# A change to a kernel

A Trainium2 kernel in Tile. Each change is traced through the code before it is run; then its result is given, and at the end why.

## The inputs

From the reference program:

~~~python
kernel_name = 'mk_macaron_d1_jaxref_r8_9a9d88'
~~~

The reference program's inputs, by name, type and shape:

~~~text
L0_attn_X: float32 [16, 256, 256]
L0_attn_Wq: float32 [256, 512]
L0_attn_Wk: float32 [256, 256]
L0_attn_Wv: float32 [256, 256]
L0_attn_Wo: float32 [512, 256]
L0_ffn_w_norm: float32 [256]
L0_ffn_w_router: float32 [256, 32]
L0_ffn_w_gate: float32 [32, 256, 176]
L0_ffn_w_up: float32 [32, 256, 176]
L0_ffn_w_down: float32 [32, 176, 256]
L0_ffn_sw_gate: float32 [256, 704]
L0_ffn_sw_up: float32 [256, 704]
L0_ffn_sw_down: float32 [704, 256]
L0_ffn_w_shared_gate: float32 [256, 1]
~~~

## The kernel

This version passes the check below.

~~~python
from contextlib import ExitStack
import numpy as np
import concourse.bass as bass
import concourse.tile as tile
from concourse import mybir
from concourse._compat import with_exitstack
F32 = mybir.dt.float32
BF16 = mybir.dt.bfloat16
I32 = mybir.dt.int32
AF = mybir.ActivationFunctionType
ALU = mybir.AluOpType
AX = mybir.AxisListType
PSUM = bass.MemoryType.PSUM
DRAM = bass.MemoryType.DRAM
P = 128
NB, T, C = 16, 256, 256
NTOK = NB * T
NT = NTOK // P
GT = 4
NG = NT // GT
GW = GT * P
NH, NKV, HD = 16, 8, 32
E, TOPK, F = 32, 4, 176
FR = 64
FE = F - FR
FS = 704
FC = [(0, 128), (128, 128), (256, 128), (384, 128), (512, 128), (640, FR)]
CAP = 128
LN_EPS = 1e-5
RMS_EPS = 1e-6
SOFTCAP = 50.0
QK_SCALE = 256.0 ** -0.5
TINY = float(np.finfo(np.float32).tiny)
XW = C + E
ET = mybir.EngineType
ROUTE_FILL, SLOT_FILL, FIRST_FILL, EXPERT_FILL, SUM_FILL, PROJECT_FILL = 3.0, 1.7, 6.0, (2.15, 2.3), 17.0, 1.5
LAST_FILL = 8.0
MASK_FILL, ROW_FILL = 4.0, 3.2
WARM = (9, 3)
AHEAD = 3
SPARE = (0.0, 0.0, 2.0, 3.0)
LAST = 4 * (NG - 1)
PROJECT_PIECES = ((2, 1), (0, 2), (2, 1), (0, 0))
_COLS = {}
_n = 0
for _name, _w in [("ident", P), ("cos", T), ("sin", T), ("triu", P), ("iota", CAP),
                  ("ustrict", P), ("last", P), ("block", P // NT), ("slot", 1), ("spare", 1), ("base", 1)]:
    _COLS[_name] = (_n, _w)
    _n += _w
NCONST = _n
def _constants():
    k = np.zeros((P, NCONST), np.float32)
    def put(name, value):
        o, w = _COLS[name]
        k[: value.shape[0], o : o + w] = value
    put("ident", np.eye(P))
    inv = (1.0 / np.float32(10000.0) ** (np.arange(0, HD, 2).astype(np.float32) / np.float32(HD))).astype(np.float32)
    freqs = np.arange(T, dtype=np.float32)[:, None] * inv[None, :]
    emb = np.concatenate([freqs, freqs], -1)
    put("cos", np.tile(np.cos(emb).T, (P // HD, 1)))
    sign = np.where(np.arange(HD) < HD // 2, -1.0, 1.0)
    put("sin", np.tile(np.sin(emb).T * sign[:, None], (P // HD, 1)))
    put("triu", np.triu(np.ones((P, P))))
    put("iota", np.tile(np.arange(CAP) + 0.5, (P, 1)))
    p = np.arange(P)[:, None]
    blocks = np.kron(np.eye(P // NT), np.ones((NT, NT)))
    put("ustrict", blocks * np.triu(np.ones((P, P)), 1))
    put("last", np.tile(p % NT == NT - 1, (1, P)))
    put("block", p // NT == np.arange(P // NT))
    put("slot", p + 0.5)
    put("spare", p + NTOK - P)
    put("base", p % NT * P)
    return k
@with_exitstack
def macaron_kernel(ctx: ExitStack, tc: tile.TileContext, X, Wq, Wk, Wv, Wo, w_norm, w_router, w_gate, w_up,
                   w_down, sw_gate, sw_up, sw_down, w_shared_gate, consts, out):
    nc = tc.nc
    xf = X.rearrange("b t c -> (b t) c")
    of = out.rearrange("b t c -> (b t) c")
    ctx.enter_context(tc.manual_schedule(engines={ET.PE}))
    cpool = ctx.enter_context(tc.tile_pool(name="consts", bufs=1))
    dram = ctx.enter_context(tc.tile_pool(name="dram", bufs=1, space=DRAM))
    stat = ctx.enter_context(tc.tile_pool(name="stat", bufs=3))
    rows = ctx.enter_context(tc.tile_pool(name="rows", bufs=2))
    big = ctx.enter_context(tc.tile_pool(name="big", bufs=2, space=PSUM))
    ps1 = ctx.enter_context(tc.tile_pool(name="ps1", bufs=2, space=PSUM))
    kc = cpool.tile([P, NCONST], F32, name="kc")
    x = cpool.tile([P, NT, C], F32, name="x")
    def load_x(g, parts=1):
        for i in range(g * GT, (g + 1) * GT, GT // parts):
            j = i + GT // parts
            nc.sync.dma_start(x[:, i:j, :], xf[i * P : j * P, :].rearrange("(t p) c -> p t c", p=P))
    load_x(0, 2)
    nc.sync.dma_start(kc[:, 0:P], consts[:, 0:P])
    def const(name, parts=P):
        o, w = _COLS[name]
        return kc[:parts, o : o + w]
    ident = const("ident")
    cosb = const("cos").unsqueeze(1).to_broadcast([P, 2, T])
    sinb = const("sin").unsqueeze(1).to_broadcast([P, 2, T])
    slot = const("slot")
    zero = cpool.tile([P, XW], F32, name="zero")
    nc.gpsimd.memset(zero, 0.0)
    power = cpool.tile([P, GT], F32, name="power")
    nc.gpsimd.memset(power, -0.5)
    wnorm = cpool.tile([P, 2], F32, name="wnorm")
    nc.sync.dma_start(wnorm, w_norm.rearrange("(c p) -> p c", p=P))
    wr = cpool.tile([P, 2, E + 1], F32, name="wr")
    nc.sync.dma_start(wr[:, :, 0:E], w_router.rearrange("(c p) e -> p c e", p=P))
    nc.sync.dma_start(wr[:, :, E : E + 1], w_shared_gate.rearrange("(c p) e -> p c e", p=P))
    sw = cpool.tile([P, 2, 2 * FS], F32, name="sw")
    swv = [w.rearrange("(c p) f -> p c f", p=P) for w in (sw_gate, sw_up)]
    f0 = FC[-1][0]
    for s in range(2):
        nc.sync.dma_start(sw[:, :, s * f0 : (s + 1) * f0], swv[s][:, :, 0:f0])
        nc.sync.dma_start(sw[:, :, 2 * f0 + s * FR : 2 * f0 + (s + 1) * FR], swv[s][:, :, f0:FS])
    load_x(1)
    swd = cpool.tile([P, len(FC), C], F32, name="swd")
    nc.sync.dma_start(swd[:, 0:5, :], sw_down[0:640, :].rearrange("(c p) d -> p c d", p=P))
    nc.gpsimd.memset(swd[FR:P, 5, :], 0.0)
    nc.sync.dma_start(swd[0:FR, 5, :], sw_down[640:FS, :])
    for g in range(2, NG):
        load_x(g)
    nc.sync.dma_start(kc[:, P:], consts[:, P:])
    triu = cpool.tile([P, P], BF16, name="triu")
    nc.vector.tensor_copy(triu, const("triu"))
    wq = cpool.tile([P, 2, 2, 2, P], F32, name="wq")
    wk = cpool.tile([P, 2, C], F32, name="wk")
    wv = cpool.tile([P, 2, C], F32, name="wv")
    wo = cpool.tile([P, 2, 2, C], F32, name="wo")
    def load_attention():
        for c in range(2):
            for m in range(2):
                for s in range(2):
                    tc.keep_in_program_order(nc.sync.dma_start(
                        wq[:, c, m, s].rearrange("p (i d) -> p i d", d=HD),
                        Wq[c * P : (c + 1) * P, m * 256 : (m + 1) * 256]
                        .rearrange("p (i s d) -> p s i d", s=2, d=HD)[:, s],
                    ))
        for w, given in ((wk, Wk), (wv, Wv)):
            tc.keep_in_program_order(nc.sync.dma_start(w, given.rearrange("(c p) d -> p c d", p=P)))
        for m in range(2):
            for i in range(4):
                tc.keep_in_program_order(nc.sync.dma_start(
                    wo[HD * i : HD * (i + 1), m],
                    Wo.rearrange("(m i s d) c -> m i d s c", m=2, i=4, s=2)[m, i],
                ))
    ones = cpool.tile([P, HD], F32, name="ones")
    nc.gpsimd.memset(ones, 1.0)
    def warm(count):
        pw = ps1.tile([P, C], F32, tag="aux", name="pw")
        for _ in range(count):
            nc.tensor.matmul(pw, lhsT=zero[:, 0:P], rhs=zero[:, 0:C], start=True, stop=True)
    warm(WARM[0])
    xnT = cpool.tile([P, 2, NTOK], F32, name="xnT")
    mask = cpool.tile([P, E, NT], BF16, name="mask")
    gate = cpool.tile([P, NT], F32, name="gate")
    xtab, acc = [], []
    for n in range(2):
        xt_ = dram.tile([NTOK + CAP, XW], F32, name=f"xtab{n}")
        nc.sync.dma_start(xt_[NTOK:, :], zero)
        xtab.append(xt_)
        acc.append(dram.tile([NTOK + CAP, C], F32, name=f"acc{n}"))
    def clear(n):
        r = (NTOK + CAP) // P
        tc.keep_in_program_order(
            nc.sync.dma_start(
                acc[n].rearrange("(p r) d -> p r d", r=r), zero[:, 0:C].unsqueeze(1).to_broadcast([P, r, C])
            )
        )
    def moments(g):
        mv = stat.tile([P, GT, 2], F32, name="mv", bufs=5)
        for t in range(GT):
            st = stat.tile([P, 6], F32, name="st")
            nc.vector.bn_stats(st, x[:, g * GT + t, :])
            nc.vector.bn_aggr(mv[:, t, :], st)
        return mv
    def root(name, mv, scale, add):
        s = stat.tile([P, GT], F32, name=name, bufs=5)
        nc.gpsimd.tensor_scalar(s, mv[:, :, 1], scale, add, ALU.mult, ALU.add)
        nc.gpsimd.tensor_tensor(s, s, power, ALU.pow)
        return s
    def route(n, g, rows):
        mv = moments(g)
        s2 = root("s2", mv, 1.0 + RMS_EPS, RMS_EPS * LN_EPS)
        s1 = root("s1", mv, 1.0, LN_EPS)
        xa = stat.tile([P, GT], F32, name="xa", bufs=5)
        nc.gpsimd.tensor_scalar(xa, s1, 0.5, 1.0, ALU.mult, ALU.add)
        xb = stat.tile([P, GT], F32, name="xb", bufs=5)
        nc.gpsimd.tensor_mul(xb, s1, mv[:, :, 0])
        nc.gpsimd.tensor_scalar_mul(xb, xb, -0.5)
        yield 0.0
        xr = rows.tile([P, GT, XW], F32, name="xr", bufs=2 if n else 3)
        for t in range(GT):
            i = g * GT + t
            nc.vector.tensor_scalar(
                xr[:, t, 0:C], x[:, i, :], mv[:, t, 0:1], s2[:, t : t + 1], ALU.subtract, ALU.mult
            )
        yield 0.0
        def mixed():
            for t in range(GT):
                i = g * GT + t
                nc.scalar.activation(
                    x[:, i, :], x[:, i, :], AF.Identity, bias=xb[:, t : t + 1], scale=xa[:, t : t + 1]
                )
        for h in range(GT // 2):
            pt = ps1.tile([P, 2, 2, P], F32, tag="mm", name="pt")
            for j in range(2):
                t = 2 * h + j
                for c in range(2):
                    nc.tensor.transpose(pt[:, c, j, :], xr[:, t, c * P : (c + 1) * P], ident)
            i0 = (g * GT + 2 * h) * P
            for c in range(2):
                nc.scalar.activation(
                    xnT[:, c, i0 : i0 + 2 * P], pt[:, c].rearrange("p j t -> p (j t)"), AF.Identity,
                    scale=wnorm[:, c : c + 1],
                )
            yield 0.5
            if h == 0:
                if n or g:
                    mixed()
                yield 0.0
        pl = ps1.tile([P, GT, E + 1], F32, tag="mm", name="pl")
        for t in range(GT):
            i = g * GT + t
            for c in range(2):
                nc.tensor.matmul(
                    pl[:, t, :], lhsT=xnT[:, c, i * P : (i + 1) * P], rhs=wr[:, c, :], start=(c == 0), stop=(c == 1)
                )
        lg = stat.tile([P, GT, E + 1], F32, name="lg", bufs=2)
        nc.vector.tensor_copy(lg, pl)
        nc.vector.tensor_copy(gate[:, g * GT : (g + 1) * GT], lg[:, :, E])
        mx = stat.tile([P, GT, 1], F32, name="mx")
        nc.vector.tensor_reduce(mx[:, :, 0], lg[:, :, 0:E], AX.X, ALU.max)
        ex = stat.tile([P, GT, E], F32, name="ex", bufs=2)
        nc.vector.tensor_sub(ex, lg[:, :, 0:E], mx.to_broadcast([P, GT, E]))
        yield 1.9
        nc.scalar.activation(ex, ex, AF.Exp)
        if n == 0 and g == 0:
            mixed()
        yield 0.0
        tot = stat.tile([P, GT, 1], F32, name="tot")
        nc.vector.tensor_reduce(tot[:, :, 0], ex, AX.X, ALU.add)
        nc.vector.reciprocal(tot, tot)
        pr = stat.tile([P, GT, E + 4], F32, name="pr", bufs=1)
        nc.vector.memset(pr[:, :, E : E + 4], -1.0)
        nc.vector.tensor_mul(ex, ex, tot.to_broadcast([P, GT, E]))
        nc.vector.scalar_tensor_tensor(pr[:, :, 0:E], ex, TINY, ex, ALU.is_ge, ALU.mult)
        nc.gpsimd.tensor_copy(xr[:, :, C:XW], pr[:, :, 0:E])
        nc.sync.dma_start(xtab[n][g * GW : (g + 1) * GW, :].rearrange("(t p) c -> p t c", p=P), xr)
        top = stat.tile([P, GT, 8], F32, name="top")
        hit = stat.tile([P, GT, E + 4], F32, name="hit", bufs=1)
        for t in range(GT):
            nc.vector.max(top[:, t, :], pr[:, t, 0:E])
        nc.vector.memset(top[:, :, TOPK:8], -1.0)
        for t in range(GT):
            nc.vector.match_replace(hit[:, t, :], top[:, t, :], pr[:, t, :], 2.0)
        nc.vector.tensor_single_scalar(
            mask[:, :, g * GT : (g + 1) * GT], hit[:, :, 0:E].rearrange("p t e -> p e t"), 1.5, ALU.is_gt
        )
        yield 0.0
    def slots(pool, idx, q):
        EG, NI = 8, P // NT
        NB_ = EG // NI
        iota = const("iota").unsqueeze(1).to_broadcast([P, NB_, CAP])
        block = [slice(NT * i, NT * (i + 1)) for i in range(NI)]
        pc = ps1.tile([P, NB_, P], F32, tag="mm", name="pc")
        for h in range(NB_):
            for i in range(NI):
                nc.tensor.matmul(
                    pc[block[i], h, :], lhsT=mask[:, q * EG + NI * h + i, :], rhs=triu, start=True, stop=True
                )
        cum = pool.tile([P, NB_, P + 1], F32, name="cum")
        nc.scalar.copy(cum[:, :, 0:P], pc)
        nc.vector.tensor_copy(cum[:, :, P : P + 1], const("base").unsqueeze(1).to_broadcast([P, NB_, 1]))
        cnt = pool.tile([P, NB_], F32, name="cnt")
        nc.vector.tensor_copy(cnt, cum[:, :, P - 1])
        yield 0.3
        px = ps1.tile([P, NB_], F32, tag="aux", name="px")
        nc.tensor.matmul(px, lhsT=const("ustrict"), rhs=cnt, start=True, stop=True)
        lo = pool.tile([P, NB_, 1], F32, name="lo")
        nc.vector.tensor_copy(lo[:, :, 0], px)
        hi = pool.tile([P, NB_, 1], F32, name="hi")
        nc.vector.tensor_add(hi[:, :, 0], lo[:, :, 0], cnt)
        hib = pool.tile([P, NB_, NI], F32, name="hib")
        nc.vector.tensor_mul(
            hib, hi.to_broadcast([P, NB_, NI]), const("block").unsqueeze(1).to_broadcast([P, NB_, NI])
        )
        yield 0.2
        pn = ps1.tile([P, EG], F32, tag="aux", name="pn")
        nc.tensor.matmul(pn, lhsT=const("last"), rhs=hib.rearrange("p h i -> p (h i)"), start=True, stop=True)
        empty = pool.tile([P, EG], F32, name="empty")
        nc.vector.tensor_scalar(empty, pn, slot, const("spare"), ALU.is_le, ALU.mult)
        sel = pool.tile([P, NB_, CAP], F32, name="sel")
        nc.vector.tensor_tensor(sel, iota, lo.to_broadcast([P, NB_, CAP]), ALU.is_ge)
        past = pool.tile([P, NB_, CAP], F32, name="past")
        nc.vector.tensor_tensor(past, iota, hi.to_broadcast([P, NB_, CAP]), ALU.is_ge)
        nc.gpsimd.tensor_sub(sel, sel, past)
        nc.vector.tensor_add(cum[:, :, 0:P], cum[:, :, 0:P], lo.to_broadcast([P, NB_, P]))
        yield 0.2
        row = pool.tile([P, NB_, NI], F32, name="row")
        for i0 in range(0, NI, 2):
            pa = [ps1.tile([P, NB_, P + 1], F32, tag="aux", name="pa") for _ in range(2)]
            for h in range(NB_):
                for j in range(2):
                    r = block[i0 + j]
                    nc.tensor.matmul(pa[j][:, h, :], lhsT=sel[r, h, :], rhs=cum[r, h, :], start=True, stop=True)
            for j in range(2):
                at = row[:, :, i0 + j]
                le = pool.tile([P, NB_, P], F32, name="le")
                nc.vector.tensor_single_scalar(le, pa[j][:, :, 0:P], slot, ALU.is_le)
                nc.vector.tensor_reduce(at, le, AX.X, ALU.add)
                nc.vector.tensor_add(at, at, pa[j][:, :, P])
            if i0 + 2 == NI:
                nc.vector.tensor_add(idx[:, q * EG : (q + 1) * EG], row.rearrange("p h i -> p (h i)"), empty)
            yield 0.5
    def shared(pool, g, last, paired, wide):
        sg = stat.tile([P, GT], F32, name="sg")
        nc.scalar.activation(sg, gate[:, g * GT : (g + 1) * GT], AF.Tanh, scale=0.5)
        nc.vector.tensor_scalar(sg, sg, 1.0, 0.125, ALU.add, ALU.mult)
        act = pool.tile([P, len(FC), GW], F32, name="act")
        cols = slice(g * GW, (g + 1) * GW)
        rest = len(FC) - 1
        for k in range(rest + 1) if paired is None else [rest, *range(rest)]:
            f0, fw = FC[k]
            pg = big.tile([P, 2, GW], F32, tag="big", name="pg")
            at = [f0, FC[-1][0] + f0] if fw == P else [2 * f0]
            for s, w0 in enumerate(at):
                for c in range(2):
                    nc.tensor.matmul(
                        pg[:, s, :], lhsT=sw[:, c, w0 : w0 + P], rhs=xnT[:, c, cols], start=(c == 0), stop=(c == 1)
                    )
            if fw == P:
                parts = [(act[:, k, :], pg[:, 0, :], pg[:, 1, :])]
            elif paired is not None:
                halves = [(slice(h * fw, (h + 1) * fw), slice(h * GW // 2, (h + 1) * GW // 2)) for h in range(2)]
                parts = [(act[r, k, t], pg[0:fw, 0, t], pg[fw : 2 * fw, 0, t]) for r, t in halves]
            else:
                nc.scalar.activation(act[:, k, :], pg[:, 0, :], AF.Tanh, scale=0.5)
                parts = [(act[0:fw, k, :], pg[0:fw, 0, :], pg[fw : 2 * fw, 0, :])]
            for si, a, b in parts:
                if fw == P or paired is not None:
                    nc.scalar.activation(si, a, AF.Tanh, scale=0.5)
                nc.vector.scalar_tensor_tensor(si, si, 1.0, a, ALU.add, ALU.mult)
                nc.vector.tensor_mul(si, si, b)
            yield 1.7 * len(at)
        if paired is not None:
            pos = big.tile([P, 2, GW], F32, tag="big", name="pos")
            pos = [pos[:, h, 0:C] for h in range(2)]
            if wide():
                pos += [ps1.tile([P, C], F32, tag="aux", name="pos") for _ in range(2)]
            else:
                more = big.tile([P, 2, GW], F32, tag="big", name="pos")
                pos += [more[:, h, 0:C] for h in range(2)]
            pos = [pos[t % 2 * 2 + t // 2] for t in range(GT)]
            for t in (0, 2, 1, 3):
                r = slice(t // 2 * FR, (t // 2 + 1) * FR)
                nc.tensor.matmul(
                    pos[t], lhsT=act[r, rest, t * P : (t + 1) * P], rhs=paired[r, :], start=True, stop=False
                )
        for n, t in enumerate(range(GT) if paired is None else (0, 2, 1, 3)):
            i = g * GT + t
            if paired is not None:
                po = pos[t]
            else:
                po = ps1.tile([P, C], F32, tag="mm", name="po")
            for k in range(rest + 1 if paired is None else rest):
                nc.tensor.matmul(
                    po, lhsT=act[:, k, t * P : (t + 1) * P], rhs=swd[:, k, :], start=(k == 0 and paired is None),
                    stop=(k == rest if paired is None else k == rest - 1),
                )
            nc.vector.scalar_tensor_tensor(x[:, i, :], po, sg[:, t : t + 1], x[:, i, :], ALU.mult, ALU.add)
            last(i)
            yield (2.6 if paired is None else 2.1 if n else 3.4)
    def expert(pool, n, e, idx, wd):
        xg = pool.tile([P, XW], F32, name="xg", bufs=AHEAD + 3)
        nc.gpsimd.indirect_dma_start(
            out=xg, out_offset=None, in_=xtab[n],
            in_offset=bass.IndirectOffsetOnAxis(ap=idx[:, e : e + 1], axis=0),
            bounds_check=NTOK + CAP - 1, oob_is_err=True,
        )
        yield
        wgu = pool.tile([P, 2, 2 * F], F32, name="wgu", bufs=3)
        for s, w in enumerate((w_gate, w_up)):
            w = w[e].rearrange("(c p) f -> p c f", p=P)
            nc.sync.dma_start(wgu[:, :, s * FE : (s + 1) * FE], w[:, :, 0:FE])
            nc.sync.dma_start(wgu[:, :, 2 * FE + s * FR : 2 * FE + (s + 1) * FR], w[:, :, FE:F])
        nc.sync.dma_start(wd[:, 0], w_down[e, 0:FE, :])
        nc.sync.dma_start(wd[0:FR, 1], w_down[e, FE:F, :])
        pt = ps1.tile([P, 2, P], F32, tag="mm", name="pte")
        for c in range(2):
            nc.tensor.transpose(pt[:, c, :], xg[:, c * P : (c + 1) * P], ident)
        xgT = pool.tile([P, 2, P], F32, name="xgT", bufs=2)
        for c in range(2):
            nc.scalar.activation(xgT[:, c, :], pt[:, c, :], AF.Identity, scale=wnorm[:, c : c + 1])
        yield
        pg = ps1.tile([P, 3, P], F32, tag="aux", name="pge")
        for n_, w0, fw in ((0, 0, FE), (2, 2 * FE, 2 * FR), (1, FE, FE)):
            for c in range(2):
                nc.tensor.matmul(
                    pg[:fw, n_, :], lhsT=wgu[:, c, w0 : w0 + fw], rhs=xgT[:, c, :], start=(c == 0), stop=(c == 1)
                )
        si = pool.tile([FE, 2, P], F32, name="sie", bufs=2)
        a = pg[:FE].rearrange("p n t -> p t n")[:, :, 0:3:2].rearrange("p t n -> p n t")
        nc.scalar.activation(si, a, AF.Tanh, scale=0.5)
        nc.vector.scalar_tensor_tensor(si, si, 1.0, a, ALU.add, ALU.mult)
        nc.vector.tensor_mul(si[:, 0, :], si[:, 0, :], pg[:FE, 1])
        nc.vector.tensor_mul(si[:FR, 1, :], si[:FR, 1, :], pg[FR : 2 * FR, 2])
        yield
        po = ps1.tile([P, C], F32, tag="aux", name="poe")
        for k in range(2):
            nc.tensor.matmul(po, lhsT=si[:, k, :], rhs=wd[:, k, :], start=(k == 0), stop=(k == 1))
        y = pool.tile([P, C], F32, name="y", bufs=4)
        nc.vector.tensor_scalar(y, po, xg[:, C + e : C + e + 1], 0.25, ALU.mult, ALU.mult)
        nc.gpsimd.indirect_dma_start(
            out=acc[n], out_offset=bass.IndirectOffsetOnAxis(ap=idx[:, e : e + 1], axis=0),
            in_=y, in_offset=None, bounds_check=NTOK + CAP - 1, oob_is_err=True, compute_op=ALU.add,
        )
        yield
    def read_sums(pool, n, g, bufs):
        a = pool.tile([P, GT, C], F32, name="a", bufs=bufs)
        nc.sync.dma_start(a, acc[n][g * GW : (g + 1) * GW, :].rearrange("(t p) c -> p t c", p=P))
        return a
    def add_sums(g, a):
        nc.gpsimd.tensor_add(x[:, g * GT : (g + 1) * GT, :], x[:, g * GT : (g + 1) * GT, :], a)
    made = [[] for _ in range(NG)]
    def project(pool, g):
        a = read_sums(pool, 0, g, 1)
        yield 0.0
        add_sums(g, a)
        yield 0.0
        mv = moments(g)
        s1 = root("s1", mv, 1.0, LN_EPS)
        hb = stat.tile([P, GT], F32, name="hb")
        nc.gpsimd.tensor_mul(hb, s1, mv[:, :, 0])
        nc.gpsimd.tensor_scalar_mul(hb, hb, -1.0)
        yield 0.0
        for t in range(GT):
            nc.scalar.activation(
                a[:, t, :], x[:, g * GT + t, :], AF.Identity, bias=hb[:, t : t + 1], scale=s1[:, t : t + 1]
            )
        yield 0.0
        hT = pool.tile([P, 2, GW], F32, name="hT")
        for p in range(GT // 2):
            pt = ps1.tile([P, 2, 2, P], F32, tag="mm", name="pta")
            for j in range(2):
                t = 2 * p + j
                for c in range(2):
                    nc.tensor.transpose(pt[:, c, j, :], a[:, t, c * P : (c + 1) * P], ident)
            nc.scalar.copy(
                hT[:, :, 2 * p * P : 2 * (p + 1) * P].rearrange("p c (j t) -> p c j t", t=P), pt
            )
            yield 0.5
        def turned(dst, weights):
            pq = ps1.tile([P, GW], F32, tag="mm", name="pq")
            for c in range(2):
                nc.tensor.matmul(pq, lhsT=weights[:, c, :], rhs=hT[:, c, :], start=(c == 0), stop=(c == 1))
            qs = pool.tile([P, 2, T], F32, name="qs", bufs=2)
            nc.vector.stream_shuffle(
                qs.rearrange("p b t -> p (b t)"), pq, [(d + HD // 2) % HD for d in range(HD)]
            )
            dst = dst.rearrange("p (b t) -> p b t", t=T)
            nc.vector.tensor_mul(dst, pq.rearrange("p (b t) -> p b t", t=T), cosb)
            nc.gpsimd.tensor_mul(qs, qs, sinb)
            nc.gpsimd.tensor_add(dst, dst, qs)
        qT = pool.tile([P, 2, 2, GW], F32, name="qT", bufs=2)
        kT = pool.tile([P, 2, GW], F32, name="kT", bufs=2)
        made[g] += [qT, kT]
        for m in range(2):
            turned(kT[:, m, :], wk[:, :, m * P : (m + 1) * P])
            yield 1.75
            for s in range(2):
                turned(qT[:, m, s, :], wq[:, :, m, s, :])
                yield 1.75
            if m == 0:
                v = pool.tile([P, GT, NKV, HD], F32, name="v", bufs=2)
                made[g].append(v)
                for p in range(GT // 2):
                    pv = ps1.tile([P, 2, C], F32, tag="mm", name="pv")
                    for j in range(2):
                        t = 2 * p + j
                        for c in range(2):
                            nc.tensor.matmul(
                                pv[:, j, :], lhsT=hT[:, c, t * P : (t + 1) * P], rhs=wv[:, c, :], start=(c == 0),
                                stop=(c == 1),
                            )
                    nc.vector.tensor_copy(
                        v[:, 2 * p : 2 * (p + 1)].rearrange("p j h d -> p j (h d)"), pv
                    )
                    yield 1.75
    def scores(pool, u, qT, kT):
        _, b, m = u
        t0 = b * T
        made = []
        for k0, w in ((0, T), (P, P)):
            dst = pool.tile([P, 4, 2, w], F32, name=f"p{w}", bufs=2)
            sc = [big.tile([P, 2, 2 * T], F32, tag="big", name="sc") for _ in range(2)]
            for i in range(4):
                r = slice(HD * i, HD * (i + 1))
                nc.tensor.matmul(
                    sc[i // 2][:, i % 2, 0 : 2 * w].rearrange("p (s t) -> p s t", s=2),
                    lhsT=kT[r, m, t0 + k0 : t0 + k0 + P], rhs=qT[r, m, :, t0 + T - w : t0 + T],
                    start=True, stop=True,
                )
            parts = [dst[:, 2 * h : 2 * h + 2].rearrange("p j s t -> p j (s t)") for h in range(2)]
            for h in range(2):
                nc.scalar.activation(parts[h], sc[h][:, :, 0 : 2 * w], AF.Tanh, scale=QK_SCALE / SOFTCAP)
            for h in range(2):
                nc.scalar.activation(parts[h], parts[h], AF.Exp, scale=SOFTCAP)
                diag = dst[:, 2 * h : 2 * h + 2, :, 0:P].rearrange("p j s t -> p (j s) t")
                nc.gpsimd.affine_select(
                    out=diag, in_=diag, compare_op=ALU.is_ge, fill=0.0,
                    base=0, pattern=[[0, 4], [1, P]], channel_multiplier=-1,
                )
            made.append(dst)
            yield made
    def late_sums(pool, pa, pb):
        dst = pool.tile([P, 4, 2, P], F32, name="plate", bufs=1)
        nc.vector.tensor_add(dst, pa[:, :, :, P:T], pb)
        return dst
    def values(pool, u, v, pa, pb, pc, yT):
        _, b, m = u
        y = ps1.tile([P, 2, T], F32, tag="aux", name="y")
        den = ps1.tile([P, 2, T], F32, tag="aux", name="den")
        late = slice(P, T)
        va, vb = [[v[:, 2 * b + j, 4 * m + i, :] for i in range(4)] for j in range(2)]
        products = [
            (y, slice(0, T), va, pa, True, False),
            (y, late, vb, pb, False, True),
        ]
        if pc is None:
            products = [(den, slice(0, T), [ones] * 4, pa, True, False)] + products
            products += [(den, late, [ones] * 4, pb, False, True)]
        else:
            products = [(den, slice(0, P), [ones] * 4, pa[:, :, :, 0:P], True, True)] + products
            products += [(den, late, [ones] * 4, pc, True, True)]
        for dst, at, w, p, start, stop in products:
            for i in range(4):
                nc.tensor.matmul(dst[HD * i : HD * (i + 1), :, at], lhsT=w[i], rhs=p[:, i], start=start, stop=stop)
        dT = pool.tile([P, 2 * T // HD, HD], F32, name="dT")
        nc.vector.transpose(dT.rearrange("p n d -> p (n d)"), den.rearrange("p s t -> p (s t)"))
        rc = stat.tile([P, 2 * T // HD, 1], F32, name="rc")
        nc.vector.reciprocal(rc, dT[:, :, 0:1])
        rb = pool.tile([P, 2 * T // HD, HD], F32, name="rb")
        nc.vector.transpose(rb, rc.to_broadcast([P, 2 * T // HD, HD]))
        nc.vector.tensor_mul(
            yT[:, m].rearrange("p s t -> p (s t)"), y.rearrange("p s t -> p (s t)"),
            rb.rearrange("p n d -> p (n d)"),
        )
    def project_out(g, b, yT):
        for qh in range(2):
            t = g * GT + 2 * b + qh
            po = ps1.tile([P, C], F32, tag="mm", name="poa")
            for c in range(4):
                nc.tensor.matmul(
                    po, lhsT=yT[:, c // 2, c % 2, qh * P : (qh + 1) * P], rhs=wo[:, c // 2, c % 2, :],
                    start=(c == 0), stop=(c == 3),
                )
            nc.vector.tensor_add(x[:, t, :], po, x[:, t, :])
    def advance(work, count=1):
        for _ in range(count if work else 0):
            next(work, None)
    class Fill:
        def __init__(self, pool, last=lambda i: None):
            self.ready = 0
            self.done = 0
            self.left = 0.0
            self.steps = 0
            self.paired = None
            self.wide = False
            self.works = [None] * NG
            self.begin = lambda g: shared(pool, g, last, self.paired, lambda: self.wide)
        def step(self):
            if self.done >= min(self.ready, NG):
                return None
            self.works[self.done] = self.works[self.done] or self.begin(self.done)
            cost = next(self.works[self.done], None)
            if cost is None:
                self.done += 1
                self.steps = 0
                return self.step()
            self.steps += 1
            return cost
        def gates(self):
            while self.steps % (len(FC) + GT) < len(FC) and self.step() is not None:
                pass
        def take(self, us):
            self.left += us
            while self.left > 0:
                cost = self.step()
                if cost is None:
                    self.left = 0.0
                    return
                self.left -= cost
        def finish(self, groups):
            while self.done < groups and self.step() is not None:
                pass
    def feed_forward(n, pool, works, fill, routed=None):
        for g, work in works.items():
            later = [works.get(g + d) for d in range(3)]
            next(work)
            if g == 0:
                next(later[1])
            fill.take(ROUTE_FILL)
            advance(work, 2)
            advance(later[1])
            if n == 0 and g == 0:
                warm(WARM[1])
            fill.take(ROUTE_FILL)
            advance(work, 2)
            advance(later[2])
            fill.ready = g + 1
            fill.take(ROUTE_FILL)
            next(work)
        if n == 0:
            routed.close()
            clear(0)
            load_attention()
        idx = pool.tile([P, E], I32, name="idx")
        fill.take(MASK_FILL)
        with tc.tile_pool(name=f"slots{n}", bufs=4, side="right", reuse_waits="tile") as sp:
            works = [slots(sp, idx, q) for q in range(E // 8)]
            for step in range(5):
                for w in works:
                    next(w)
                    fill.take(SLOT_FILL if step < 3 else ROW_FILL)
        fill.take(FIRST_FILL)
        wds = [pool.tile([FE, 2, C], F32, name=f"wd{i}") for i in range(3)]
        for wd in wds:
            nc.gpsimd.memset(wd[FR:FE, 1, :], 0.0)
        steps = [expert(pool, n, e, idx, wds[e % 3]) for e in range(E)]
        twice = pool.tile([P, C], F32, name="twice")
        for h in range(2):
            nc.sync.dma_start(twice[h * FR : (h + 1) * FR, :], sw_down[640:FS, :])
        fill.paired = twice
        for e in range(AHEAD):
            next(steps[e])
        with tc.manual_schedule(engines={ET.Pool}):
            for e in range(E + 2):
                if e + AHEAD < E:
                    next(steps[e + AHEAD])
                for late in range(3):
                    if 0 <= e - late < E:
                        next(steps[e - late], None)
                fill.take(EXPERT_FILL[n])
    sh = ctx.enter_context(tc.tile_pool(name="shared", bufs=1))
    fill = Fill(sh)
    proj = ExitStack()
    with tc.tile_pool(name="ffn0", bufs=1) as pool:
        rows0 = ExitStack()
        xrows = rows0.enter_context(tc.tile_pool(name="rows0", bufs=3, side="right"))
        first = {g: route(0, g, xrows) for g in range(NG)}
        advance(first[0], 2)
        feed_forward(0, pool, first, fill, rows0)
        if n == 0:
            fill.paired = None
        clear(1)
        ordered = ExitStack()
        ordered.enter_context(tc.manual_schedule(engines={ET.DVE, ET.Activation, ET.Pool}))
        pp = proj.enter_context(tc.tile_pool(name="proj", bufs=1, side="right", reuse_waits="tile"))
        projects = {0: project(pp, 0)}
        next(projects[0])
        fill.take(SUM_FILL)
        advance(projects[0], 2)
        fill.take(FIRST_FILL)
        next(projects[0])
        fill.take(PROJECT_FILL)
        advance(projects[0], 2)
        fill.finish(2)
        projects[1] = project(pp, 1)
        for k in range(8):
            advance(projects[1], k in (0, 2, 4, 6))
            advance(projects[0])
            fill.take(PROJECT_FILL if k < 6 else 0.0)
        advance(projects[1], 2)
        projects[2] = project(pp, 2)
        next(projects[2])
    def store(i, tiles=1):
        nc.sync.dma_start(
            of[i * P : (i + tiles) * P, :].rearrange("(t p) c -> p t c", p=P), x[:, i : i + tiles, :]
        )
    sums, late = {}, []
    def end(i, engine=nc.vector):
        if i // GT in sums:
            engine.tensor_add(x[:, i, :], x[:, i, :], sums[i // GT][:, i % GT, :])
            store(i)
        else:
            late.append(i)
    fill2 = Fill(sh, end)
    units = [(g, b, m) for g in range(NG) for b in range(2) for m in range(2)]
    with tc.tile_pool(name="attn", bufs=1, reuse_waits="tile") as pool:
        probs, outs, routing = {}, {}, {}
        def spare_time(us):
            (fill if fill.done < NG else fill2).take(us)
        for k in range(len(units) + 2):
            g, j = divmod(k, 4)
            u = units[k] if k < len(units) else None
            mine, ahead = projects.get(g + 1), projects.get(g + 2)
            def unit_values():
                if 1 <= k <= len(units):
                    d = units[k - 1]
                    if d[2] == 0:
                        outs[d[:2]] = pool.tile([P, 2, 2, T], F32, name="yT")
                    values(pool, d, made[d[0]][2], *probs.pop(d), outs[d[:2]])
            if 1 <= k <= len(units):
                d = units[k - 1]
                probs[d].append(late_sums(pool, *probs[d]) if 1 < k <= LAST else None)
            if u:
                parts = scores(pool, u, *made[g][:2])
                next(parts)
            if k >= 2 and units[k - 2][2] == 1:
                d = units[k - 2][:2]
                project_out(*d, outs.pop(d))
            before, behind = PROJECT_PIECES[j] if k != 1 else PROJECT_PIECES[j][::-1]
            advance(mine, before)
            if k == LAST:
                fill2.step()
            if mine is None and j % 2 == 0:
                unit_values()
            if u:
                probs[u] = next(parts)
            if j == 0:
                advance(routing.get(g - 2))
            if j == 2:
                advance(routing.get(g - 2))
            if mine is not None or j % 2:
                unit_values()
            if j == 3 and k > LAST:
                advance(routing.get(g - 1))
                advance(routing.get(g - 2))
            if j == 3 and k < LAST:
                advance(ahead)
            if k == LAST - 2:
                fill2.gates()
            elif k == LAST + 4:
                fill2.step()
            elif LAST - 2 < k < LAST + 3:
                if k != LAST + 1:
                    fill2.step()
            elif not LAST - 5 <= k < LAST - 2:
                spare_time(SPARE[j])
            if j == 3 and k < LAST:
                advance(routing.get(g - 1))
                advance(routing.get(g - 2))
            advance(mine, behind)
            if j == 1 and g >= 1:
                routing[g - 1] = route(1, g - 1, rows)
                next(routing[g - 1])
                advance(routing.get(g - 2))
                fill2.ready = max(g - 1, 0)
            if j == 2:
                advance(routing.get(g - 1))
                advance(ahead)
            if j == 0:
                advance(routing.get(g - 2))
            fill.finish(min(g + 3, NG))
            if j == 3:
                advance(ahead)
            elif j < 2:
                advance(ahead)
            if j == 3 and g + 3 < NG:
                projects[g + 3] = project(pp, g + 3)
                next(projects[g + 3])
        advance(routing[NG - 2], 2)
        advance(routing[NG - 1])
        fill2.ready = NG - 1
        fill2.take(LAST_FILL)
        ordered.close()
    proj.close()
    with tc.tile_pool(name="ffn1", bufs=1, reuse_waits="tile") as pool:
        feed_forward(1, pool, {NG - 1: routing[NG - 1]}, fill2)
        begun = fill2.done
        with tc.tile_pool(name="sums", bufs=1, side="right", reuse_waits="tile") as sp:
            for g in [begun, *range(begun), *range(begun + 1, NG)]:
                sums[g] = read_sums(sp, 1, g, NG)
            for g in range(begun):
                add_sums(g, sums[g])
                store(g * GT, GT)
            for i in late:
                if i // GT >= begun:
                    end(i, nc.gpsimd)
            fill2.wide = True
            fill2.finish(NG)
_INS = ["L0_attn_X", "L0_attn_Wq", "L0_attn_Wk", "L0_attn_Wv", "L0_attn_Wo", "L0_ffn_w_norm", "L0_ffn_w_router",
        "L0_ffn_w_gate", "L0_ffn_w_up", "L0_ffn_w_down", "L0_ffn_sw_gate", "L0_ffn_sw_up", "L0_ffn_sw_down",
        "L0_ffn_w_shared_gate"]
def kernel(**inputs):
    import concourse.bacc as bacc
    from concourse.bass_utils import run_bass_kernel_spmd
    nc = bacc.Bacc("TRN2", target_bir_lowering=False, num_devices=1)
    arrays, args = {}, []
    given = {name: np.ascontiguousarray(inputs[name]) for name in _INS}
    given["constants"] = _constants()
    for name, a in given.items():
        arrays[f"in_{name}"] = a
        args.append(nc.dram_tensor(f"in_{name}", a.shape, mybir.dt.from_np(a.dtype), kind="ExternalInput").ap())
    args.append(nc.dram_tensor("out_0", (NB, T, C), F32, kind="ExternalOutput").ap())
    with tile.TileContext(nc) as tc:
        macaron_kernel(tc, *args)
    return run_bass_kernel_spmd(nc, [arrays], core_ids=[0]).results[0]["out_0"]
~~~

## The check

Each version is built for the chip and then run in the instruction-level simulator with its race detector on. The run must end, and the outputs must be finite and agree with the reference within bounds. A version can fail by a data race, a semaphore race, a deadlock, NaN or inf, wrong values, a read of memory that it has not written, or a refusal by the build. The simulator fills memory that was never written with NaN and refuses most reads of bytes that still belong to an earlier tile. Tile gives a tile its slot at its first write; tiles of one tag take their slots in the order in which the code first writes them, while other ready work may be reordered; a deadlock over slots is found when the kernel is built.

## Change 1, to the kernel above

~~~diff
--- before.py
+++ after.py
@@ -180,6 +180,7 @@
         nc.gpsimd.tensor_scalar(s, mv[:, :, 1], scale, add, ALU.mult, ALU.add)
         nc.gpsimd.tensor_tensor(s, s, power, ALU.pow)
         return s
+    turned = {}
     def route(n, g, rows):
         mv = moments(g)
         s2 = root("s2", mv, 1.0 + RMS_EPS, RMS_EPS * LN_EPS)
@@ -220,20 +221,45 @@
                 if n or g:
                     mixed()
                 yield 0.0
-        pl = ps1.tile([P, GT, E + 1], F32, tag="mm", name="pl")
-        for t in range(GT):
-            i = g * GT + t
+        if n == 0 or g == NG - 1:
+            pl = ps1.tile([P, GT, E + 1], F32, tag="mm", name="pl")
+            for t in range(GT):
+                i = g * GT + t
+                for c in range(2):
+                    nc.tensor.matmul(
+                        pl[:, t, :], lhsT=xnT[:, c, i * P : (i + 1) * P], rhs=wr[:, c, :], start=(c == 0),
+                        stop=(c == 1),
+                    )
+            lg = stat.tile([P, GT, E + 1], F32, name="lg", bufs=2)
+            nc.vector.tensor_copy(lg, pl)
+            nc.vector.tensor_copy(gate[:, g * GT : (g + 1) * GT], lg[:, :, E])
+        else:
+            plt = ps1.tile([P, P], F32, tag="mm", name="plt")
             for c in range(2):
-                nc.tensor.matmul(
-                    pl[:, t, :], lhsT=xnT[:, c, i * P : (i + 1) * P], rhs=wr[:, c, :], start=(c == 0), stop=(c == 1)
-                )
-        lg = stat.tile([P, GT, E + 1], F32, name="lg", bufs=2)
-        nc.vector.tensor_copy(lg, pl)
-        nc.vector.tensor_copy(gate[:, g * GT : (g + 1) * GT], lg[:, :, E])
+                for t in range(GT):
+                    i = g * GT + t
+                    nc.tensor.matmul(
+                        plt[E * t : E * (t + 1), :], lhsT=wr[:, c, 0:E], rhs=xnT[:, c, i * P : (i + 1) * P],
+                        start=(c == 0), stop=(c == 1),
+                    )
+            lt = turned["pool"].tile([P, P], F32, name="lt")
+            nc.scalar.copy(lt, plt)
+            yield 0.5
+            pl = ps1.tile([P, GT, E], F32, tag="mm", name="pl")
+            nc.tensor.transpose(pl.rearrange("p t e -> p (t e)"), lt, ident)
+            lg = stat.tile([P, GT, E + 1], F32, name="lg", bufs=2)
+            nc.vector.tensor_copy(lg[:, :, 0:E], pl)
         mx = stat.tile([P, GT, 1], F32, name="mx")
         nc.vector.tensor_reduce(mx[:, :, 0], lg[:, :, 0:E], AX.X, ALU.max)
         ex = stat.tile([P, GT, E], F32, name="ex", bufs=2)
         nc.vector.tensor_sub(ex, lg[:, :, 0:E], mx.to_broadcast([P, GT, E]))
+        if n and g < NG - 1:
+            for t in range(GT):
+                i = g * GT + t
+                junk = turned["pool"].tile([P, C], BF16, name="junk")
+                nc.vector.scalar_tensor_tensor(
+                    junk, xr[:, t, 0:C], 1.0, turned["gate"], ALU.mult, ALU.mult, accum_out=gate[:, i : i + 1]
+                )
         yield 1.9
         nc.scalar.activation(ex, ex, AF.Exp)
         if n == 0 and g == 0:
@@ -541,7 +567,7 @@
         nc.vector.transpose(dT.rearrange("p n d -> p (n d)"), den.rearrange("p s t -> p (s t)"))
         rc = stat.tile([P, 2 * T // HD, 1], F32, name="rc")
         nc.vector.reciprocal(rc, dT[:, :, 0:1])
-        rb = pool.tile([P, 2 * T // HD, HD], F32, name="rb")
+        rb = dT
         nc.vector.transpose(rb, rc.to_broadcast([P, 2 * T // HD, HD]))
         nc.vector.tensor_mul(
             yT[:, m].rearrange("p s t -> p (s t)"), y.rearrange("p s t -> p (s t)"),
@@ -690,6 +716,11 @@
     units = [(g, b, m) for g in range(NG) for b in range(2) for m in range(2)]
     with tc.tile_pool(name="attn", bufs=1, reuse_waits="tile") as pool:
         probs, outs, routing = {}, {}, {}
+        turned["pool"] = pool
+        turned["gate"] = pool.tile([P, C], F32, name="wg")
+        wn = pool.tile([P, 4, 2, P], F32, name="plate", bufs=1).rearrange("p i s t -> p (i s t)")[:, 0:C]
+        nc.sync.dma_start(turned["gate"], w_shared_gate.rearrange("c e -> e c").to_broadcast([P, C]))
+        nc.sync.dma_start(wn, w_norm.unsqueeze(0).to_broadcast([P, C]))
         def spare_time(us):
             (fill if fill.done < NG else fill2).take(us)
         for k in range(len(units) + 2):
@@ -725,6 +756,10 @@
                 advance(routing.get(g - 2))
             if mine is not None or j % 2:
                 unit_values()
+            if k == 1:
+                nc.vector.tensor_mul(turned["gate"], turned["gate"], wn)
+            if j == 1 and g >= 2:
+                advance(routing.get(g - 2))
             if j == 3 and k > LAST:
                 advance(routing.get(g - 1))
                 advance(routing.get(g - 2))
~~~

### Trace

1. Hunks in order.
- (a) `turned = {}`: a new dict in the kernel scope.
- (b) In `route`, for `n == 1` and `g < 7`: a transposed logits matmul into `plt` (PSUM tag "mm"), a copy to `lt`, one more `yield 0.5`, a PE transpose into `pl` and a copy to `lg[:, :, 0:E]`. Four `scalar_tensor_tensor` then write `junk` and `gate[:, i]`.
- (c) In `values`, `rb = dT` replaces a tile.
- (d) In the attn pool: tile `wg`, a second tile named "plate", and two sync DMAs.
- (e) At `k == 1`, a multiply of `turned["gate"]` by `wn`; at `j == 1 and g >= 2`, one more advance.

2. Names. `project` has its own `def turned(dst, weights)`. Does it clobber the dict? That binding is local to `project`; `route` and the main body see the outer dict. `turned["pool"]` is set before the unit loop. Routes with `n == 0` never read it, and route 7 with `n == 1` takes the first branch because of `g == NG - 1`. Routes 0 to 6 must finish inside the attn pool, which step 3 counts.

3. Generator count. The old route had 8 yields; the new middle routes have 9.
- Route 0: k=5 gives 1 (`next(routing[g - 1])`), k=6 gives 2, k=7 gives 3, k=8 gives 4 and 5 (two `j == 0` advances), k=9 gives 6 (new) and 7, k=10 gives 8, k=11 gives 9.
- Route 5: k=25 gives 1, k=26 gives 2, k=27 gives 3 (k < 28), k=28 gives 4 and 5, k=29 gives 6 and 7, k=30 gives 8, k=31 gives 9 through `j == 3 and k > LAST`.
- Route 6: k=29, 30, 31 give 1 to 3; k=32 (g=8, j=0) gives 4 and 5; k=33 gives 6 and 7; `advance(routing[NG - 2], 2)` gives 8 and 9, still inside the pool.
- Route 7: still 8 yields: 1 at k=33, 2 after the loop, then `feed_forward` gives 1+2+2+1.

Every mask write falls in the last chunk reached, so all are issued.

4. Is `gate` ready before `shared` reads it? The gate is now written in chunk 7 (after the new yield), where it used to be in chunk 6. `fill2.ready = max(g - 1, 0)` admits group g-2 right after `advance(routing.get(g - 2))` at j=1. At k=9 that advance is the seventh, so route 0's gate is issued first. At k=33 ready becomes 7 and route 6 has just had its seventh. The new advance is exactly what keeps this true.

5. Transposed logits. `plt[E * t : E * (t + 1), :]` covers partitions 0, 32, 64 and 96, with `lhsT=wr[:, c, 0:E]` of [128, 32] and rhs [128, 128]; the output is 128 fp32 columns, inside one bank. With c outermost, four groups are open at once in one bank. Does the start of t=1 clear t=0's bits? The Trainium skill's PSUM page says a first matmul clears the bank only over the quadrants it writes, and that groups in different quadrants are independent. All four use K=128, so these are column tiles, not different row tiles.

6. Layout. Row 32t+e of `plt` holds expert e for token i*128+col. After `nc.tensor.transpose(pl.rearrange(...), lt, ident)`, `pl[tok, t, e]` is that logit, as the old `pl` had it. All operands are fp32 and `ident` is 128 by 128. `lg[:, :, E]` stays unwritten here; the later readers `mx` and `ex` take only `lg[:, :, 0:E]`, so no unwritten byte is read.

7. Slots of "mm" (2). `plt` is read by `nc.scalar.copy(lt, plt)` in the same chunk and `pl` by the DVE copy in its chunk, so no "mm" tile waits across a yield for a reader. `lt` has one slot: route 0 writes it at k=9 and PE reads it at the seventh advance of the same k; route 1 writes at k=13. ACT for the next `lt` waits on an older PE instruction. No cycle forms.

8. Gate arithmetic. The old gate was the sum over channels of xr·w_norm·w_shared_gate, through `xnT`. The new one multiplies `xr[:, t, 0:C]` by `wg`, which holds w_shared_gate·w_norm in natural channel order. `xr` columns 0 to 255 are written in chunk 2 and not altered; chunk 9 writes only `C:XW`. The `rows` slot for route r is freed after the chunk 9 DMA at g=r+2, and route r+2 first writes at g=r+3, j=2 (route 7 after the loop).

`accum_out` is an fp32 column; only the discarded `junk` is bf16. The VectorE page describes fp32 internal compute, and accumulator output as a separate accumulator read. The Trainium skill does not say which reduction this particular instruction applies or whether the builder objects to a bf16 main output; a sum is the needed reading, and some risk stays here. Both SBUF tensor inputs start at partition 0, so the quadrant hang condition does not arise.

9. Broadcast loads. `w_shared_gate` of (256, 1) becomes (1, 256) and is broadcast to 128 partitions; `w_norm.unsqueeze(0)` likewise. A source may repeat, as the DMA page notes. Both destinations are fully written [128, 256] before `nc.vector.tensor_mul` at k=1, and the first route read is at k=9.

10. "plate" with `bufs=1`. Could `late_sums` take the slot while `wn` lives? Its first call is k=2 (`1 < k <= LAST`); the multiply at k=1 is the last reader of `wn` and precedes it on the in-order DVE. The first-write order, `wn` then `dst`, matches the code, so the slot passes on cleanly. The shapes are equal.

11. `rb = dT`. `reciprocal` reads `dT[:, :, 0:1]` into `rc`; the second transpose reads `rc` and overwrites `dT`. Input and output are different tiles; the overwrite follows the last reader of the old content, and Tile orders that pair. The final multiply reads the new content. The next `values` rewrites `dT` after it.

12. Space. Added per partition: `lt` 512, `junk` 512, `wg` 1024, in all 2048 bytes. Removed: `rb`, 512 fp32, 2048 bytes. The pool is level, given that "plate" is one tag by its name, as `late_sums` names it.

13. Weighing. No certain fault was met. The riskiest new access is the `gate` column written through `accum_out` and read by `shared`; the added seventh advance before `fill2.ready` closes its order. The remaining doubt is the builder's treatment of that instruction with bf16 output. The forecast is a pass.

Verdict before the run: it passes the check (chance of passing: 84 in 100).

### Result

The version passed the check. It also gave the right result on a Trainium2 chip.

## Why change 1 passed

A near version deadlocked:

~~~text
DeadlockException: Deadlock detected!
Tile a_3405 (needed by I-3406, InstDMACopy from kernel.py::448) is waiting for a slot of tag 'a' (without tag= or offset=, a tile's tag is its name) of pool 'proj' (bufs=1); all of that tag's slots are held by a_3100.
Tile plate_3246 (needed by I-3247, InstTensorTensor from kernel.py::545) is waiting for a slot of tag 'plate' (without tag= or offset=, a tile's tag is its name) of pool 'attn' (bufs=1); all of that tag's slots are held by plate_3107.
If the tiles on a line above must be live at the same time, raise bufs= for their tag or give some of them another tag.
  line 833, in kernel: with tile.TileContext(nc) as tc:
~~~

From that version to this one:

~~~diff
--- before.py
+++ after.py
@@ -757,5 +757,5 @@
             if mine is not None or j % 2:
                 unit_values()
-            if k == 2:
+            if k == 1:
                 nc.vector.tensor_mul(turned["gate"], turned["gate"], wn)
             if j == 1 and g >= 2:
~~~

The near fault is the single slot of tag "plate". `wn` takes it first, through `name="plate", bufs=1`; `late_sums` asks for the same tag. Its first call is at k=2 (`1 < k <= LAST`; at k=1 the entry is `None`), near the top of the iteration. The last reader of `wn` is `nc.vector.tensor_mul(turned["gate"], turned["gate"], wn)`, further down the iteration. `ordered.enter_context(tc.manual_schedule(engines={ET.DVE, ...}))` keeps DVE in program order.

Under `if k == 1:` the multiply is issued one iteration before the first `late_sums`, so the slot frees in time. Under `if k == 2:` the add of `late_sums` stands ahead of the multiply on DVE: the add needs the slot, and the slot needs the multiply. The message says this: plate_3246, needed by an InstTensorTensor, waits on plate_3107, which is `wn` by the code. The other tile line, a_3405 waiting on a_3100, is likely a consequence: the work that would free `a` stands behind the blocked DVE. The one differing line is that condition.

The rule comes from the message and the code: a tile cannot get a one-slot tag while its holder's last reader is queued behind it on an in-order engine.

The trace in hindsight. The forecast was right. Step 10 decided it: it placed the first `late_sums` at k=2 and the multiply at k=1 on in-order DVE, the very margin that the near version removes. Step 13 still ranked the `accum_out` write as the riskiest access, although the plate reuse was one iteration from a deadlock. Recounted: nine yields in the new middle routes, routes 0, 5 and 6 at nine advances, route 7 at eight, and 2048 bytes added against 2048 removed. No step's conclusion is false, but step 13's "added seventh advance" is misnamed: at k=9 the added advance is the sixth, as step 3 counts it, and the one already in the code becomes the seventh.

Step 8 rested on a guess about `accum_out` with a bf16 main output. The result settles it for this instruction: the build accepts it, and the values agree in the simulator and on the chip.

To carry over. When a setup tile borrows a one-slot tag of a later tile, check that its last reader is issued before the first write of the next tile of that tag on the same in-order engine, within the iteration as well as across iterations.
